# A change to a kernel

A Trainium2 kernel in raw Bass. Each change is traced through the code before it is run; then its result is given, and at the end why.

## The inputs

The reference program's inputs, by name, type and shape:

~~~text
L0_attn_x: float32 [4, 512, 128]
L0_attn_Wq: float32 [128, 128]
L0_attn_bq: float32 [128]
L0_attn_Wk: float32 [128, 128]
L0_attn_bk: float32 [128]
L0_attn_Wv: float32 [128, 128]
L0_attn_bv: float32 [128]
L0_attn_Wo: float32 [128, 128]
L0_attn_bo: float32 [128]
L0_ffn_W_r: float32 [128, 128]
L0_ffn_W_k: float32 [128, 128]
L0_ffn_W_v: float32 [128, 128]
L0_ffn_mu_r: float32 [128]
L0_ffn_mu_k: float32 [128]
L0_c: float32 [4, 128]
L0_wmod: float32 [128, 768]
~~~

## The kernel

This version passes the check below. Parts that the changes do not touch are left out, as marked.

~~~python
import struct
from contextlib import ExitStack
import concourse.bass as bass
from concourse import mybir
F32 = mybir.dt.float32
BF16 = mybir.dt.bfloat16
ACT = mybir.ActivationFunctionType
ALU = mybir.AluOpType
AX = mybir.AxisListType
P = 128
EPS = 1e-5
GATE_FLOOR = 0.25
MASKED = -1e30
ONES = struct.unpack("<f", struct.pack("<I", 0x3F803F80))[0]
def adaln_block(nc, x, Wq, bq, Wk, bk, Wv, bv, Wo, bo, W_r, W_k, W_v, mu_r, mu_k, c, wmod, out):
    B, S, E = x.shape
    D = 8
    NT = S // P
    BLK = 64
    NB = S // BLK
    REACH = P // BLK
    WIN = 2 * REACH + 1
    PAIRS = E // D // 2
    GP = 4
    NG = PAIRS // GP
    NGROUPS = B * NG
    STEPS = NGROUPS * NB
    PARTS = 3
    PRODUCTS = [(0, 0), (0, 1), (0, 2), (1, 0), (1, 1), (2, 0)]
    MAX_ROW = len(PRODUCTS)
    VW = 32
    RING = 4
    LAG = 1
    UNITS = GP * NB // 2
    WARM = 20, 7, 5, 42
    WARM_BETWEEN = 2
    WARM_ROWS = 6
    OPENING = UNITS - 1
    CAUGHT_UP = [[(UNITS - 1, UNITS), (UNITS + 1,)], [(UNITS + 2,), (UNITS + 3,)], [(UNITS + 6,), (UNITS + 7,)]]
    BETWEEN = UNITS + 4, UNITS + 5
    EXTRA = 12, 13
    ORDER = {(False, False, False): (3, 2), (False, False, True): (1, 2), (False, True, False): (3, 1), (False, True, True): (2, 0),
             (True, False, False): (2, 2), (True, False, True): (1, 2), (True, True, False): (3, 1), (True, True, True): (1, 2)}
    assert E == P and S % P == 0 and NG * GP == PAIRS and GP * VW == P
    STATS, DEVIATION, NORMAL, NORMAL_END, TURN, Q, K, V, Q_END, K_END = range(10)
    PREPARE_AT = {2: [9, 11, 12, 13, 14, 15, 17, 19, 16, 18], 3: [15, 16, 19, 20, 22, 23, 25, 32, 24, 27]}
    (COLUMNS, SPREAD, SIZE, FLOOR, SPREAD_END, SIZE_END, FLOOR_END, BIAS, TURN_WEIGHTS, GATED, FOLD, FOLD_END) = range(12)
    GATES_AT = [2, 3, 4, 5, 6, 7, 8, 9, 9, 10, 28, 30]
    (OUT_TURN, OUT, STATS2, DEVIATION2, NORMAL2, NORMAL2_END, TURN2, DIFFERENCE, MIX_GATE, MIX_KEY, GATE, KEY, SQUARE,
     VALUE, SUM) = range(15)
    FINISH_AT = {0: [20, 21, 22, 23, 26, 27, 28, 29, 30, 31, 31, 33, 33, 35, 36],
                 1: [36, 38, 39, 40, 41, 42, 44, 45, 46, 47, 47, 49, 49, 52, 53],
                 2: [51, 53, 54, 54, 55, 55, 57, 58, 58, 58, 60, 61, 61, 63, 64]}
    MOVES_AT = {1: [(5, Q, 1), (6, K, 1), (7, Q_END, 1), (9, K_END, 1)],
                2: [(15, Q, 0), (17, Q_END, 0), (18, K, 0), (19, K_END, 0), (20, Q, 1), (21, Q_END, 1), (22, K, 1), (23, K_END, 1)],
                3: [(24, Q, 0), (26, Q_END, 0), (27, K, 0), (28, K_END, 0), (29, Q, 1), (30, Q_END, 1), (31, K, 1), (32, K_END, 1)]}
    COPIES_AT = {2: 10, 3: 11}
    ROWS_FROM = 3 * P
    HALF = NT // 2
    FINISHES = [(0, 0, NT), (1, 0, NT), (2, 0, NT), (3, 0, HALF), (3, HALF, NT)]
    HURRIED = B - 2
    TAIL = [(3, OUT_TURN), (3, OUT), (4, OUT_TURN), (3, STATS2), (3, DEVIATION2), (4, OUT), (4, STATS2), (4, DEVIATION2),
            (3, NORMAL2), (3, TURN2), (4, NORMAL2), (3, GATE), (4, TURN2), (3, KEY), (3, SQUARE), (4, GATE), (4, KEY),
            (4, SQUARE), (3, VALUE), (3, SUM), (4, VALUE), (4, SUM)]
    WARM_END = {(4, OUT): 14, (3, TURN2): 4}
    TILES_TO = [NT, 2 * NT, 3 * NT, 3 * NT + HALF, 4 * NT]
    ctx = ExitStack()
    with ctx:
        def sb(name, shape, dt=F32):
            return ctx.enter_context(nc.sbuf_tensor(name, shape, dt))
        def sem(name):
            return ctx.enter_context(nc.semaphore(name))
        pe, dve, act, pool, sp = nc.tensor, nc.vector, nc.scalar, nc.gpsimd, nc.sync
        xt = sb("xt", [P, B * NT, E])
        w_in = sb("w_in", [P, 7, E])
        wqk = sb("wqk", [P, 2, E])
        wT = sb("wT", [P, 7, E])
        wo_gated = sb("wo_gated", [P, B, E])
# ... lines 79 to 86 left out
        siluT = sb("siluT", [P, B])
        modT = sb("modT", [P, 4, B])
        g_sign = sb("g_sign", [P, 2, B * E])
        gates = sb("gates", [P, B, 2, E])
# ... lines 91 to 94 left out
        band = sb("band", [P, 4, BLK], BF16)
        minus_half = sb("minus_half", [P, NT])
        fills = sb("fills", [P, 2])
        zero_col, ones_col = fills[:, 0:1], fills[:, 1:2]
        warm = sb("warm", [P, 1])
        stats = sb("stats", [P, 2, NT, 6])
# ... lines 101 to 123 left out
        gate_r = sb("gate_r", [P, NT, E])
# ... lines 125 to 128 left out
        ps = ctx.enter_context(nc.psum_tensor("ps", [P, 4, 2, 512], F32))
        ps_sum = ps[:, 3, 1, :]
# ... lines 131 to 137 left out
        MIX, SMALL, COPIES = 4 * 16, 5 * 16, 4 * 16
        MOVES = len(PRODUCTS) * 16
        OUTS = len(FINISHES) * 16
        slot_full = [sem(f"slot_full{n}") for n in range(4)]
        PLACE = {}
# ... lines 143 to 164 left out
        def full(*key):
            slot, bank, count = PLACE[key]
            return slot_full[slot], count
        def bank_of(*key):
            slot, bank, count = PLACE[key]
            return ps[:, slot, bank, :]
        def slot_of(*key):
            return ps[:, PLACE[key][0], :, :]
        def window(i):
            lo, hi = max(i - REACH, 0), min(i + REACH + 1, NB)
            return lo, hi, BLK * (lo - i + REACH), BLK * (hi - i + REACH)
        def group(n):
            return divmod(n, NG)
        def max_units(s, half):
            if s < len(CAUGHT_UP):
                return list(CAUGHT_UP[s][half])
            first = UNITS + 4 + 2 * (s - 1) + half + sum(s > extra for extra in EXTRA)
            return [u for u in range(first, first + 1 + (half and s in EXTRA)) if u < NGROUPS * UNITS]
        def split_at(s):
            return [(n, h) for n in range(1, NGROUPS) for h in range(2) if s == NB * (n - 1) + 3 + 4 * h - ((n, h) > (2, 0))]
        def turned_at(s, half):
            return [] if half else split_at(s - 1)
        def opening_at(q):
            return {2: [TURN], 5: [V], 12: [Q]}.get(q, [])
        def preparing_at(s):
            return [(1, stage) for at, stage in enumerate((K, Q_END, K_END)) if s == at] + [(b, stage) for b, steps in PREPARE_AT.items() for stage, at in enumerate(steps) if s == at]
        def moving_at(s):
            return [(b, stage, g) for b, moves in MOVES_AT.items() for at, stage, g in moves if s == at]
        def gating_at(s):
            return [stage for stage, at in enumerate(GATES_AT) if s == at]
        def finishing_at(s):
            return [(f, stage) for f, steps in FINISH_AT.items() for stage, at in enumerate(steps) if s == at]
        def passing_at(s):
            return bool({stage for b, stage in preparing_at(s) if b > 1} & {TURN, Q, K, V} or normalised_at(s)
                        or set(gating_at(s)) & {COLUMNS, SPREAD, SPREAD_END, TURN_WEIGHTS}
                        or {stage for f, stage in finishing_at(s)} & {OUT_TURN, OUT, TURN2, GATE, KEY, VALUE})
        def order_at(s):
            if s % NB == LAG or not max_units(s, 1):
                return 3, 2
            return ORDER[tuple(passing_at(t) for t in (s - 1, s, s + 1))]
        def normalised_at(s):
            found = [(n, 0, NT) for n in range(NGROUPS - 1) if s == NB * (n + 1) + 2 + (n == NGROUPS - 2)]
            return found + [(NGROUPS - 1, 0, HALF)] * (s == STEPS - 1)
        def ended_at(s):
            n, i = divmod(s, NB)
            if n == NGROUPS - 1 and i == NB // 2 - 1 + REACH:
                return [(n, 0, HALF)]
            return [(n, HALF if n == NGROUPS - 1 else 0, NT)] * (i == NB - 1)
        FULL_HIGH = slice(1, WIN, WIN - 2), slice(0, 3, 2)
        LOW_HIGH = slice(0, WIN, WIN - 1), slice(1, 3)
        LOW_FULL = slice(0, WIN - 1, WIN - 2), slice(1, 4, 2)
        LOW, HIGH = (slice(0, 1), slice(1, 2)), (slice(WIN - 1, WIN), slice(2, 3))
        def edges(i):
            return HIGH if i < REACH else LOW if i >= NB - REACH else LOW_HIGH
        def words(t):
            return t.rearrange("p a s -> p (a s)").bitcast(F32)
        def first_norm(b):
            if b == 1:
                return mean_var1[:, :, :], rstd1[:, :], xn1[:, :, :]
            return mean_var[:, 0, :, :], rstd[:, 0, :], xn[:, 0, :, :]
        def pe_program():
# ... lines 226 to 234 left out
            def unit(*key):
                slot = units[0] % 3
                units[0] += 1
                return ps[:, slot, :, :], place(key, slot, (0, 1))
            def bank(*key, at=(3, 0), roomy=False):
                slot, n = divmod(spare[0] % 6, 2) if roomy else at
                spare[0] += roomy
                return ps[:, slot, n, :], place(key, slot, (n,))
            def keep_warm(times, to):
                for t in range(times):
                    pe.transpose(to[:, 0:P], identF[:, :], identF[:, :])
            def turn_first(b, at=(3, 0)):
                pe.wait_ge(xn_set, NT * (b + 1))
                to, filled = bank("xnT", b, at=at)
                for t in range(NT):
                    e = pe.transpose(to[:, t * P:(t + 1) * P], first_norm(b)[2][:, t, :], identF[:, :])
                e.then_inc(filled)
            def project(b, k, at=(3, 0)):
                if k == 0:
                    pe.wait_ge(hT_set, b + 1)
                    if b == 0:
                        pe.wait_ge(wqk_set, 2)
                to, filled = bank("qk", b, k, at=at)
                pe.matmul(to, wqk[:, k, :], hT[:, b % 2, :], start=True, stop=True).then_inc(filled)
            def project_v(b, at=(3, 0)):
                if b == 0:
                    pe.wait_ge(v_w_in, 16)
                to, filled = bank("v", b, at=at)
                for i in range(NB):
                    for m in range(2):
                        e = pe.matmul(to[BLK * m:BLK * (m + 1), BLK * i:BLK * (i + 1)], hT[:, b % 2, BLK * i:BLK * (i + 1)],
                                      w_in[:, 2, :].rearrange("c (p m d) -> c m p d", m=2, d=D)[:, m, :, :],
                                      start=True, stop=True)
                e.then_inc(filled)
            def prepare(b, stage):
                if stage == TURN:
                    turn_first(b)
                elif stage in (Q, K):
                    project(b, stage - Q, at=(3, 1) if (b, stage) == (1, K) else (3, 0))
                elif stage == V:
                    project_v(b)
            def masked_in_place(to, m, half, masks):
                where, kinds = masks
                wide = to[BLK * half:BLK * (half + 1), m, 0:WIN * BLK].rearrange("p (w s) -> p w s", w=WIN)
                half_rows = slice(BLK * m, BLK * (m + 1))
                pe.matmul(wide[:, where, :], identB[half_rows, half_rows], band[half_rows, kinds, :], start=True, stop=False,
                          skip_group_check=True)
# ... lines 282 to 310 left out
            def turn_maxima(n, h, to):
                pe.wait_ge(parts_set, 2 * n + h + 1)
                return pe.transpose(to[0:2 * PARTS * GP * NB // 4, 0:P // 2].bitcast(BF16),
                                    max_parts[:, h, :, :, :, :].rearrange("p i m c a -> p (i m c a)"), identB[:, :])
# ... lines 315 to 355 left out
            def normalise(n, t0, t1):
                pe.wait_ge(sums_out, n + 1 + (t0 > 0))
                to, filled = bank("sums", n, t0, roomy=t0 > 0)
                for t in range(t0, t1):
                    e = pe.transpose(to[:, t * P:(t + 1) * P], sums_T[:, n % 2, t * P:(t + 1) * P], identF[:, :])
                e.then_inc(filled)
            def gate(stage):
                if stage == COLUMNS:
                    pe.wait_ge(wmod_rest_in, 16)
                    to, filled = bank("mod2")
                    for k, j in enumerate((3, 4)):
                        e = pe.matmul(to[:, k * B:(k + 1) * B], wmod_sb[:, j * E:(j + 1) * E], siluT[:, :], start=True, stop=True)
                    e.then_inc(filled)
                elif stage in (SPREAD, SPREAD_END):
                    k = (stage - SPREAD) // (SPREAD_END - SPREAD)
                    to, filled = bank("gates", k)
                    for t in range(2):
                        b = 2 * k + t
                        e = pe.matmul(to[:, t * 2 * E:(t + 1) * 2 * E], siluT[:, b:b + 1].to_broadcast([P, P]),
                                      wmod_sb[:, :].rearrange("p (k e) -> p k e", k=6)[:, 2::3, :], start=True, stop=True)
                    e.then_inc(filled)
                elif stage == TURN_WEIGHTS:
                    pe.wait_ge(mix_in, MIX)
                    to, filled = bank("mixes")
                    for k in range(3):
                        e = pe.transpose(to[:, k * E:(k + 1) * E], w_in[:, 4 + k, :], identF[:, :])
                    e.then_inc(filled)
            def finish(f, stage):
                b, t0, t1 = FINISHES[f]
                if stage == OUT_TURN:
                    pe.wait_ge(o_set, NG * b + NG + (t0 > 0))
                    to, filled = bank("o", f, roomy=b == B - 1)
                    for t in range(t0, t1):
                        e = pe.transpose(to[:, t * P:(t + 1) * P], o_tok[:, t, :], identF[:, :])
                    e.then_inc(filled)
                elif stage == OUT:
                    pe.wait_ge(oT_set, f + 1)
                    if f == 0:
                        pe.wait_ge(gated_set, 2)
                    to, filled = bank("wo", f, roomy=b == B - 1)
                    for t in range(t0, t1):
                        e = pe.matmul(to[:, t * P:(t + 1) * P], o_T[:, t * P:(t + 1) * P], wo_gated[:, b, :],
                                      start=True, stop=True)
                    e.then_inc(filled)
                elif stage == TURN2:
                    pe.wait_ge(xn2_set, TILES_TO[f])
                    to, filled = bank("xn2T", f, roomy=b == B - 1)
                    for t in range(t0, t1):
                        e = pe.transpose(to[:, t * P:(t + 1) * P], xn[:, 1, t, :], identF[:, :])
                    e.then_inc(filled)
                elif stage == GATE:
                    pe.wait_ge(h2_set, f + 1)
                    if f == 0:
                        pe.wait_ge(wT_set, 3)
                    if b < B - 1:
                        pe.wait_ge(mixed_set, 2 * f + 1)
                    else:
                        pe.wait_ge(wT_set, 7)
                    to, filled = bank("r", f, roomy=b == B - 1)
                    for t in range(t0, t1):
                        if b < B - 1:
                            e = pe.matmul(to[:, t * P:(t + 1) * P], mixed[:, 0, t * P:(t + 1) * P], wT[:, 5, :],
                                          start=True, stop=True)
                        for before in range(2 if b == B - 1 else 0):
                            e = pe.matmul(to[:, t * P:(t + 1) * P], h2[:, 1 - before + t * P:1 - before + (t + 1) * P],
                                          wT[:, before, :], start=before == 0, stop=before == 1, skip_group_check=True)
                    e.then_inc(filled)
                elif stage == KEY:
                    if b < B - 1:
                        pe.wait_ge(mixed_set, 2 * f + 2)
                    to, filled = bank("k2", f, roomy=b == B - 1)
                    if b < B - 1:
                        e = pe.matmul(to, wT[:, 6, :], mixed[:, 1, :], start=True, stop=True)
                    for before in range(2 if b == B - 1 else 0):
                        e = pe.matmul(to[:, P * t0:P * t1], wT[:, 2 + before, :], h2[:, 1 - before + P * t0:1 - before + P * t1],
                                      start=before == 0, stop=before == 1)
                    e.then_inc(filled)
                elif stage == VALUE:
                    pe.wait_ge(sq_set, f + 1)
                    to, filled = bank("v2", f, roomy=b == B - 1)
                    for t in range(t0, t1):
                        e = pe.matmul(to[:, t * P:(t + 1) * P], k_sq[:, t * P:(t + 1) * P], wv_gated[:, b, :],
                                      start=True, stop=True)
                    e.then_inc(filled)
            pe.wait_ge(identF_set, 1)
            keep_warm(WARM[0], ps_sum)
            pe.wait_ge(silu_set, 1)
            to, filled = bank("c", at=(0, 0))
            pe.transpose(to[:, 0:B], c_tmp[:, 1, :], identF[0:B, 0:B]).then_inc(filled)
            keep_warm(WARM[1], ps_sum)
            pe.wait_ge(siluT_set, 1)
            pe.wait_ge(wmod_in, 16)
            to, filled = bank("mod", at=(0, 1))
            for k in range(2):
                e = pe.matmul(to[:, k * B:(k + 1) * B], wmod_sb[:, k * E:(k + 1) * E], siluT[:, :], start=True, stop=True)
            e.then_inc(filled)
            turn_first(0, at=(1, 1))
            pe.wait_ge(small_in, SMALL)
            pe.wait_ge(turned_set, 1)
            to, filled = bank("cols", at=(1, 0))
            pe.transpose(to[:, 0:2], rows_turned[:, :], identF[0:2, 0:2])
            pe.transpose(to[:, 8:13], rows[:, :], identF[0:5, 0:5]).then_inc(filled)
            keep_warm(WARM[2], ps_sum)
            project(0, 0, at=(2, 0))
            project(0, 1, at=(2, 1))
            project_v(0, at=(3, 1))
            keep_warm(WARM[3], ps[:, 3, 0, :])
            def passing(s):
                for b, stage in preparing_at(s):
                    if b > 1:
                        prepare(b, stage)
                for stage in gating_at(s):
                    gate(stage)
                for f, stage in finishing_at(s):
                    finish(f, stage)
                for n, t0, t1 in normalised_at(s):
                    normalise(n, t0, t1)
            def first_rows(h):
                to, filled = bank("rows", 0, h)
                turn_maxima(0, h, to[:, ROWS_FROM:]).then_inc(filled)
# ... lines 476 to 481 left out
            prepare(1, K)
            for s in range(STEPS + LAG):
                if s == REACH:
                    for q in BETWEEN:
                        max_scores(q)
                    pe.wait_ge(rows_out, 2)
                    keep_warm(WARM_ROWS, ps[:, 3, 0, :])
                sums_behind, passing_behind = order_at(s)
                for unit_of_step in range(4):
# ... lines 491 to 507 left out
        def act_program():
            def modulated(b):
                if b == 0:
                    act.wait_ge(modT_set, 2)
                elif b >= 2:
                    act.wait_ge(*full("v", b - 2))
                act.wait_ge(*full("xnT", b))
                act.activation(hT[:, b % 2, :], bank_of("xnT", b), ACT.Identity, bias=modT[:, 0, b:b + 1],
                               scale=modT[:, 1, b:b + 1]).then_inc(hT_set)
            def split_first(b, k):
                if k == 0 and b == 0:
# ... lines 519 to 529 left out
                if b:
                    act.activation(qk32[:, k, :], made, ACT.Identity, bias=bias).then_inc(hi_set)
                act.activation(qk_parts_of[b % 2][:, k, 0, :], made, ACT.Identity, bias=bias).then_inc(hi_set)
            def split_second(b, k):
                act.wait_ge(rest_set, 2 * b + k + 1)
                act.copy(qk_parts_of[b % 2][:, k, 1, :], qk_rest[:, k, :]).then_inc(mid_set)
            def values(b):
                act.wait_ge(vals_set, 2 * (b + 1))
                act.wait_ge(*full("v", b))
                act.copy(vals[b][0:BLK, :, :, 0:D],
                         bank_of("v", b)[0:BLK, :].rearrange("p (i h d) -> p i h d", i=NB, d=D)).then_inc(v0_set)
                if b < 2:
                    act.copy(vals[b][BLK:P, :, :, 16:16 + D],
                             bank_of("v", b)[BLK:P, :].rearrange("p (i h d) -> p i h d", i=NB, d=D)).then_inc(v1_set)
            def prepare(b, stage):
                if stage == TURN:
                    modulated(b)
                elif stage in (Q, K):
                    split_first(b, stage - Q)
                elif stage == V:
                    values(b)
                elif stage in (Q_END, K_END):
                    split_second(b, stage - Q_END)
            def move_maxima(n, h):
# ... lines 554 to 556 left out
                act.wait_ge(*full("rows", n, h))
                act.copy(max_rows[:, h, :], bank_of("rows", n, h)[0:2 * PARTS * GP * NB // 4, ROWS_FROM:ROWS_FROM + P // 2].bitcast(BF16)).then_inc(rows_out)
            def exp_scores(s, half):
                lo, hi, c0, c1 = window(s % NB)
# ... lines 561 to 563 left out
                act.activation(probs[:, s % RING, half::2, c0:c1], slot_of("exp", s, half)[:, :, c0:c1], ACT.Exp).then_inc(probs_set)
            def sums(n, t0, t1, s):
                if n >= 2:
                    act.wait_ge(*full("sums", n - 2, 0))
                act.wait_ge(pv_done, s + 1)
                act.copy(sums_T[:, n % 2, P * t0:P * t1], ps_sum[:, P * t0:P * t1]).then_inc(sums_out)
            def gate(stage):
                if stage == TURN_WEIGHTS:
                    act.wait_ge(cols_set, 5)
                    act.wait_ge(*full("mixes"))
                    act.copy(wT[:, 4, :], bank_of("mixes")[:, 2 * E:3 * E]).then_inc(wT_set)
                    for k in range(2):
                        act.copy(wT[:, 5 + k, :], bank_of("mixes")[:, k * E:(k + 1) * E]).then_inc(wT_set)
                elif stage in (FOLD, FOLD_END):
                    k = (stage - FOLD) // (FOLD_END - FOLD)
                    act.wait_ge(wT_set, 3)
                    for before in range(2):
                        act.activation(wT[:, 2 * k + before, :], wT[:, 5 + k, :], ACT.Identity,
                                       scale=cols[:, 3 + k + 2 * before:4 + k + 2 * before]).then_inc(wT_set)
            def finish(f, stage):
                b, t0, t1 = FINISHES[f]
                ts, columns = slice(t0, t1), slice(P * t0, P * t1)
                before = min(f - 1, 2)
                if stage == OUT_TURN:
                    if f:
                        act.wait_ge(*full("wo", before))
                    act.wait_ge(*full("o", f))
                    act.activation(o_T[:, columns], bank_of("o", f)[:, columns], ACT.Identity, bias=cols[:, 2:3],
                                   scale=2.0).then_inc(oT_set)
                elif stage == TURN2:
                    if f == 0:
                        act.wait_ge(h2_zero, 1)
                        act.wait_ge(mod2_set, 2)
                    else:
                        act.wait_ge(mixed_set, 2 * min(f, B - 1))
                    act.wait_ge(*full("xn2T", f))
                    act.activation(h2[:, 1 + P * t0:1 + P * t1], bank_of("xn2T", f)[:, columns], ACT.Identity,
                                   bias=modT[:, 2, b:b + 1], scale=modT[:, 3, b:b + 1]).then_inc(h2_set)
                elif stage == GATE:
                    if f:
                        act.wait_ge(y_set, before + 1)
                    act.wait_ge(*full("r", f))
                    act.activation(gate_r[:, ts, :].rearrange("p t e -> p (t e)"), bank_of("r", f)[:, columns], ACT.Tanh,
                                   scale=0.5).then_inc(r_set)
                elif stage == KEY:
                    if f:
                        act.wait_ge(x2_set, before + 1)
                    act.wait_ge(*full("k2", f))
                    act.activation(k_relu[:, columns], bank_of("k2", f)[:, columns], ACT.Relu).then_inc(relu_set)
                elif stage == SQUARE:
                    if f:
                        act.wait_ge(*full("v2", before))
                    act.wait_ge(relu_set, f + 1)
                    act.square(k_sq[:, columns], k_relu[:, columns]).then_inc(sq_set)
# ... lines 618 to 640 left out
            for s in range(STEPS + LAG + 1):
                if s == STEPS - NB + LAG:
                    sums(NGROUPS - 2, 0, NT, s - LAG - 1)
                if s < STEPS:
                    exp_scores(s, 0)
                if s == 1:
                    move_maxima(0, 1)
                    place_maxima(act, 0, 1)
                for n, h in turned_at(s, 0):
                    move_maxima(n, h)
                for n, t0, t1 in ended_at(s - LAG - 1) if s > LAG else []:
                    if t1 == NT and n != NGROUPS - 2:
                        sums(n, t0, t1, s - LAG - 1)
                if s < STEPS:
                    exp_scores(s, 1)
                for n, h in turned_at(s, 1):
# ... lines 657 to 661 left out
                for f, stage in finishing_at(s):
                    finish(f, stage)
            for f, stage in TAIL:
                finish(f, stage)
        def dve_program():
            steps = [0]
            def step(instruction):
                instruction.then_inc(dve_steps)
                steps[0] += 1
            def deviation(source, at, u, mv, made):
                for t, tile in zip(at, source):
                    step(dve.bn_stats(stats[:, u, t, :], xt[:, tile, :]))
                dve.wait_ge(dve_steps, steps[0])
                for t in at:
                    dve.bn_aggr(mv[:, t, :], stats[:, u, t, :]).then_inc(made)
            def first_deviation(b, t0, t1):
                if t0 == 0:
                    dve.wait_ge(x_in[b], 16)
                    if b >= 2:
                        dve.wait_ge(rstd_set, b)
                        dve.wait_ge(xn_set, NT * b)
                mv, rs, to = first_norm(b)
                deviation(range(NT * b + t0, NT * b + t1), range(t0, t1), 0, mv, var_set)
            def normal(tiles, at, mv, rs, to, made):
                for t, tile in zip(at, tiles):
                    dve.tensor_scalar(to[:, t, :], xt[:, tile, :], mv[:, t, 0:1], rs[:, t:t + 1],
                                      ALU.subtract, ALU.mult).then_inc(made)
            def first_normal(b):
                dve.wait_ge(rstd_set, b + 1)
                mv, rs, to = first_norm(b)
                normal(range(NT * b, NT * (b + 1)), range(NT), mv, rs, to, xn_set)
            def rest_of(k):
                dve.wait_ge(hi_set, k + 1)
                dve.scalar_tensor_tensor(qk_rest[:, k, :], bank_of("qk", 0, k), cols[:, k:k + 1],
                                         qk_parts_of[0][:, k, 0, :], ALU.add, ALU.subtract).then_inc(rest_set)
            def low_of(k):
                dve.wait_ge(mid_set, k + 1)
                dve.tensor_tensor(qk_parts_of[0][:, k, 2, :], qk_rest[:, k, :], qk_parts_of[0][:, k, 1, :],
                                  ALU.subtract).then_inc(lo_set)
            def values(b):
                dve.wait_ge(v0_set, b + 1)
                dve.tensor_copy(vals[b][BLK:P, :, :, 16:16 + D],
                                bank_of("v", b)[BLK:P, :].rearrange("p (i h d) -> p i h d", i=NB, d=D)).then_inc(v1_set)
            def prepare(b, stage):
                if stage in (STATS, DEVIATION):
                    first_deviation(b, HALF * (stage - STATS), HALF * (stage - STATS + 1))
            def maxima(q):
                n, u = divmod(q, UNITS)
# ... lines 710 to 717 left out
                dve.tensor_reduce(neg_max[:, n % 2, h, blk, :, pp], slot_of("max", q)[:, :, BLK * w0:BLK * (w1 + 1)], AX.X,
                                  ALU.max, negate=True).then_inc(neg_max_set)
            def sums(n, t0, t1, s):
                dve.wait_ge(*full("sums", n - 2, 0))
                dve.wait_ge(pv_done, s + 1)
                dve.tensor_copy(sums_T[:, n % 2, P * t0:P * t1], ps_sum[:, P * t0:P * t1]).then_inc(sums_out)
            def normalise(n, t0, t1):
                b, g = group(n)
                ts, nt = slice(t0, t1), t1 - t0
                if n and g == 0:
                    dve.wait_ge(*full("o", b - 1))
                dve.wait_ge(*full("sums", n, t0))
                turned = bank_of("sums", n, t0)[:, P * t0:P * t1].rearrange("p (t h w) -> p t h w", t=nt, w=16)
                step(dve.reciprocal(inv[:, n % 2, ts, :], turned[:, :, :, D]))
                dve.wait_ge(dve_steps, steps[0])
                dst = o_tok[:, ts, :].rearrange("p t (g h d) -> p t g h d", g=NG, d=D)[:, :, g, :, :]
                dve.tensor_tensor(dst, turned[:, :, :, 0:D],
                                  inv[:, n % 2, ts, :].unsqueeze(3).to_broadcast([P, nt, 2 * GP, D]), ALU.mult).then_inc(o_set)
            def gate(stage):
                if stage == COLUMNS:
                    dve.wait_ge(*full("mod2"))
                    made = bank_of("mod2")[:, 0:2 * B].rearrange("p (k b) -> p k b", k=2)
                    dve.tensor_copy(modT[:, 2:3, :], made[:, 0:1, :]).then_inc(mod2_set)
                    dve.tensor_scalar(modT[:, 3:4, :], made[:, 1:2, :], 1.0, None, ALU.add).then_inc(mod2_set)
                elif stage in (SPREAD, SPREAD_END):
                    k = (stage - SPREAD) // (SPREAD_END - SPREAD)
                    dve.wait_ge(*full("gates", k))
                    dve.tensor_scalar(g_sign[:, k, :], bank_of("gates", k), 0.0, 0.5, ALU.is_ge, ALU.subtract).then_inc(g_set)
                elif stage in (SIZE, SIZE_END):
                    k = (stage - SIZE) // (SIZE_END - SIZE)
                    dve.wait_ge(g_set, 2 * k + 1)
                    dve.scalar_tensor_tensor(g_size[:, k, :], g_sign[:, k, :], 2.0, bank_of("gates", k), ALU.mult, ALU.mult).then_inc(g_set)
                elif stage in (FLOOR, FLOOR_END):
                    k = (stage - FLOOR) // (FLOOR_END - FLOOR)
                    dve.wait_ge(g_set, 2 * k + 2)
                    dve.scalar_tensor_tensor(g_size[:, k, :], g_size[:, k, :], GATE_FLOOR, g_sign[:, k, :], ALU.max, ALU.mult).then_inc(gates_set)
            def finish(f, stage):
                b, t0, t1 = FINISHES[f]
                ts, columns = slice(t0, t1), slice(P * t0, P * t1)
                hurried, before = b >= HURRIED, min(f - 1, 2)
                xb = xt[:, NT * b + t0:NT * b + t1, :]
                if stage == OUT:
                    dve.wait_ge(biased, b + 1)
                    dve.wait_ge(*full("wo", f))
                    dve.tensor_tensor(xb, bank_of("wo", f)[:, columns].rearrange("p (t e) -> p t e", e=E), xb,
                                      ALU.add).then_inc(x1_set)
                elif stage == STATS2:
                    if f:
                        dve.wait_ge(rstd2_set, before + 1)
                        dve.wait_ge(xn2_set, TILES_TO[before])
                    dve.wait_ge(x1_set, f + 1)
                    end = t1 if hurried else HALF
                    deviation(range(NT * b + t0, NT * b + end), range(t0, end), 1, mean_var[:, 1, :, :], var2_set)
                elif stage == DEVIATION2 and not hurried:
                    deviation(range(NT * b + HALF, NT * b + t1), range(HALF, t1), 1, mean_var[:, 1, :, :], var2_set)
                elif stage == NORMAL2 and hurried:
                    dve.wait_ge(*full("xn2T", before))
                    dve.wait_ge(rstd2_set, f + 1)
                    normal(range(NT * b + t0, NT * b + t1), range(t0, t1), mean_var[:, 1, :, :], rstd[:, 1, :], xn[:, 1, :, :], xn2_set)
                elif stage == DIFFERENCE and b < B - 1:
                    if f:
                        dve.wait_ge(*full("v2", f - 1))
                    dve.wait_ge(h2_set, f + 1)
                    dve.tensor_tensor(h2_diff[:, :], h2[:, 0:S], h2[:, 1:1 + S], ALU.subtract).then_inc(diff_set)
                elif stage in (MIX_GATE, MIX_KEY) and b < B - 1:
                    k = stage - MIX_GATE
                    if f:
                        dve.wait_ge(*full("k2", f - 1))
                    dve.wait_ge(diff_set, f + 1)
                    dve.scalar_tensor_tensor(mixed[:, k, :], h2_diff[:, :], cols[:, 5 + k:6 + k], h2[:, 1:1 + S],
                                             ALU.mult, ALU.add).then_inc(mixed_set)
                elif stage == VALUE:
                    if f:
                        dve.wait_ge(x2_set, before + 1)
                    dve.wait_ge(*full("v2", f))
                    dve.scalar_tensor_tensor(y2[:, ts, :].rearrange("p t e -> p (t e)"),
                                             gate_r[:, ts, :].rearrange("p t e -> p (t e)"), 1.0, bank_of("v2", f)[:, columns],
                                             ALU.add, ALU.mult).then_inc(y_set)
                elif stage == SUM and hurried:
                    dve.wait_ge(y_set, f + 1)
                    dve.tensor_tensor(xb, xb, y2[:, ts, :], ALU.add).then_inc(x2_set)
            dve.memset(h2[:, 0:1], 0.0).then_inc(h2_zero)
            first_deviation(0, 0, NT)
            dve.wait_ge(c_tanh, 1)
            dve.scalar_tensor_tensor(c_tmp[:, 1, :], c_tmp[:, 0, :], 1.0, c_sb[:, :], ALU.add, ALU.mult).then_inc(silu_set)
            first_normal(0)
            dve.wait_ge(*full("c"))
            dve.tensor_scalar(siluT[:, :], bank_of("c")[:, 0:B], 0.5, None, ALU.mult).then_inc(siluT_set)
            dve.wait_ge(qk_w_in, 32)
            for k, scale in enumerate((D ** -0.5, 1.0)):
                dve.tensor_scalar(wqk[:, k, :].rearrange("c (a d p) -> c a d p", a=P // (GP * D), d=D),
                                  w_in[:, k, :].rearrange("c (a p d) -> c a d p", p=GP, d=D), scale, None,
                                  ALU.mult).then_inc(wqk_set)
            dve.wait_ge(*full("mod"))
            dve.tensor_copy(modT[:, 0, :], bank_of("mod")[:, 0:B]).then_inc(modT_set)
            dve.tensor_scalar(modT[:, 1, :], bank_of("mod")[:, B:2 * B], 1.0, None, ALU.add).then_inc(modT_set)
            dve.wait_ge(*full("cols"))
            dve.tensor_scalar(cols[:, 0:1], bank_of("cols")[:, 0:1], D ** -0.5, None, ALU.mult).then_inc(cols_set)
            dve.tensor_copy(cols[:, 1:2], bank_of("cols")[:, 1:2]).then_inc(cols_set)
            dve.tensor_scalar(cols[:, 2:3], bank_of("cols")[:, 10:11], 2.0, None, ALU.mult).then_inc(cols_set)
            dve.tensor_copy(cols[:, 3:5], bank_of("cols")[:, 11:13]).then_inc(cols_set)
            dve.tensor_scalar(cols[:, 5:7], bank_of("cols")[:, 11:13], -1.0, 1.0, ALU.mult, ALU.add).then_inc(cols_set)
            first_deviation(1, 0, NT)
            dve.wait_ge(identF_set, 1)
            dve.tensor_copy(identB[:, :], identF[:, :]).then_inc(identB_set)
            dve.wait_ge(cols_set, 2)
            rest_of(0)
            rest_of(1)
            low_of(0)
            low_of(1)
            first_normal(1)
            for q in range(OPENING):
                maxima(q)
                for stage in opening_at(q):
                    prepare(1, stage)
            for s in range(STEPS + LAG):
                for q in BETWEEN if s == REACH else ():
                    maxima(q)
                for q in max_units(s, 0):
                    maxima(q)
                for b, stage in preparing_at(s):
                    prepare(b, stage)
                for stage in gating_at(s):
                    gate(stage)
                for f, stage in finishing_at(s):
                    finish(f, stage)
                for n, t0, t1 in ended_at(s - LAG - 1) if s > LAG else []:
                    if t1 < NT:
                        sums(n, t0, t1, s - LAG - 1)
                for n, t0, t1 in normalised_at(s):
                    normalise(n, t0, t1)
                for q in max_units(s, 1):
                    maxima(q)
                for b, stage in preparing_at(s):
                    if stage == V:
                        values(b)
            normalise(NGROUPS - 1, HALF, NT)
            for f, stage in TAIL:
                finish(f, stage)
        def pool_program():
            steps = [0]
            def step(instruction):
                instruction.then_inc(pool_steps)
                steps[0] += 1
            def inverse_deviation(to, variance, made):
                step(pool.tensor_scalar(to, variance, EPS, None, ALU.add))
                pool.wait_ge(pool_steps, steps[0])
                pool.tensor_tensor(to, to, minus_half[:, 0:to.shape[1]], ALU.pow).then_inc(made)
            def normal(u, b, t0, t1, made):
                for t in range(t0, t1):
                    pool.tensor_scalar(xn[:, u, t, :], xt[:, NT * b + t, :], mean_var[:, u, t, 0:1], rstd[:, u, t:t + 1],
                                       ALU.subtract, ALU.mult).then_inc(made)
            def rest_of(b, k):
                pool.wait_ge(hi_set, 4 * b + 2 * k)
                pool.tensor_tensor(qk_rest[:, k, :], qk32[:, k, :], qk_parts_of[b % 2][:, k, 0, :],
                                   ALU.subtract).then_inc(rest_set)
            def low_of(b, k):
                pool.wait_ge(mid_set, 2 * b + k + 1)
                pool.tensor_tensor(qk_parts_of[b % 2][:, k, 2, :], qk_rest[:, k, :], qk_parts_of[b % 2][:, k, 1, :],
                                   ALU.subtract).then_inc(lo_set)
            def first_inverse(b):
                pool.wait_ge(var_set, NT * (b + 1))
                mv, rs, to = first_norm(b)
                inverse_deviation(rs, mv[:, :, 1], rstd_set)
            def prepare(b, stage):
                if stage == DEVIATION:
                    first_inverse(b)
                elif stage == NORMAL:
                    pool.wait_ge(rstd_set, b + 1)
                    pool.wait_ge(*full("xnT", 0 if b == 2 else b - 1))
                    normal(0, b, 0, HALF, xn_set)
                elif stage == NORMAL_END:
                    normal(0, b, HALF, NT, xn_set)
                elif stage in (Q, K):
                    rest_of(b, stage - Q)
                elif stage in (Q_END, K_END):
                    low_of(b, stage - Q_END)
            def split_maxima(n, h):
# ... lines 896 to 899 left out
                pool.wait_ge(neg_max_set, UNITS * n + UNITS // 2 * (h + 1))
                step(pool.tensor_copy(parts[0], nm))
                pool.wait_ge(pool_steps, steps[0])
                step(pool.tensor_tensor(rest, nm, parts[0], ALU.subtract))
                pool.wait_ge(pool_steps, steps[0])
                step(pool.tensor_copy(parts[1], rest))
                pool.wait_ge(pool_steps, steps[0])
                pool.tensor_tensor(parts[2], rest, parts[1], ALU.subtract).then_inc(parts_set)
            def clear_vals(b):
# ... lines 909 to 918 left out
            def gate(stage):
                if stage == BIAS:
                    pool.wait_ge(bo_in, 16)
                    pool.wait_ge(gates_set, 2)
                    pool.tensor_scalar(bo_rows[:, :], bo_rows[:, :], 2.0, None, ALU.mult).then_inc(gates_set)
                    pool.wait_ge(gates_set, 3)
                    pool.tensor_tensor(bo_gated[:, :, :], gates[:, :, 0, :], bo_rows[:, :].unsqueeze(1).to_broadcast([P, B, E]),
                                       ALU.mult).then_inc(bo_set)
                elif stage == GATED:
                    pool.wait_ge(wT_set, 1)
                    pool.wait_ge(mix_in, MIX)
                    pool.tensor_tensor(wo_gated[:, :, :], gates[:, :, 0, :], w_in[:, 3, :].unsqueeze(1).to_broadcast([P, B, E]),
                                       ALU.mult).then_inc(gated_set)
                    pool.tensor_tensor(wv_gated[:, :, :], gates[:, :, 1, :], wT[:, 4, :].unsqueeze(1).to_broadcast([P, B, E]),
                                       ALU.mult).then_inc(gated_set)
            def add_bias(b):
                xb = xt[:, NT * b:NT * (b + 1), :]
                pool.wait_ge(xn_set, NT * (b + 1))
                pool.wait_ge(bo_set, 1)
                pool.tensor_tensor(xb, xb, bo_gated[:, b, :].unsqueeze(1).to_broadcast([P, NT, E]), ALU.add).then_inc(biased)
            def finish(f, stage):
                b, t0, t1 = FINISHES[f]
                hurried, before = b >= HURRIED, min(f - 1, 2)
                xb = xt[:, NT * b:NT * (b + 1), :]
                if stage == OUT_TURN and b < B - 1:
                    add_bias(b)
                elif stage == DEVIATION2:
                    if f:
                        pool.wait_ge(xn2_set, TILES_TO[before])
                    pool.wait_ge(var2_set, TILES_TO[f])
                    inverse_deviation(rstd[:, 1, t0:t1], mean_var[:, 1, t0:t1, 1], rstd2_set)
                elif stage == NORMAL2 and not hurried:
                    pool.wait_ge(rstd2_set, f + 1)
                    if f:
                        pool.wait_ge(*full("xn2T", f - 1))
                    normal(1, b, 0, HALF, xn2_set)
                elif stage == NORMAL2_END and not hurried:
                    normal(1, b, HALF, NT, xn2_set)
                elif stage == SUM and not hurried:
                    pool.wait_ge(y_set, f + 1)
                    pool.tensor_tensor(xb, xb, y2[:, :, :], ALU.add).then_inc(x2_set)
            pool.memset(identF[:, :], 0.0).then_inc(zeroed)
            pool.memset(minus_half[:, :], -0.5).then_inc(half_set)
            pool.memset(fills[:, 0:1], 0.0).then_inc(half_set)
            pool.memset(fills[:, 1:2], ONES).then_inc(half_set)
# ... lines 964 to 1015 left out
        def moved(queue, to, b, g, r, k, part, arrived):
            queue.dma_start(to[r:P:D, GP * g:GP * (g + 1), :],
                            qk_parts_of[b % 2][BLK * g:BLK * (g + 1), k, part, :]).then_inc(arrived, 16)
# ... lines 1019 to 1032 left out
        def copy_constants(queue, b):
            for ops in (q_ops, k_ops):
                for r in range(MAX_ROW, D):
                    queue.dma_start(ops[b][r:P:D, :, :], ops[0][D - 1:P:D, :, :]).then_inc(copied_in[b], 16)
        def sp_program():
            def load_x(b):
                sp.dma_start(xt[:, NT * b:NT * (b + 1), :], x[b].rearrange("(t p) e -> p t e", p=P)).then_inc(x_in[b], 16)
# ... lines 1040 to 1050 left out
            def store(f):
                b, t0, t1 = FINISHES[f]
                sp.wait_ge(x2_set, f + 1)
                sp.dma_start(out[b].rearrange("(t p) e -> p t e", p=P)[:, t0:t1, :],
                             xt[:, NT * b + t0:NT * b + t1, :]).then_inc(out_done, 16)
# ... lines 1056 to 1098 left out
_INS = ['L0_attn_x', 'L0_attn_Wq', 'L0_attn_bq', 'L0_attn_Wk', 'L0_attn_bk', 'L0_attn_Wv', 'L0_attn_bv',
        'L0_attn_Wo', 'L0_attn_bo', 'L0_ffn_W_r', 'L0_ffn_W_k', 'L0_ffn_W_v', 'L0_ffn_mu_r', 'L0_ffn_mu_k',
        'L0_c', 'L0_wmod']
def kernel(**inputs):
# ... lines 1103 to 1108 left out
    for name in _INS:
        a = _np.ascontiguousarray(inputs[name])
        arrays[f"in_{name}_dram"] = a
        args.append(nc.dram_tensor(f"in_{name}_dram", a.shape, _mybir.dt.from_np(a.dtype), kind="ExternalInput").ap())
    shape = inputs['L0_attn_x'].shape
    args.append(nc.dram_tensor("out_0_dram", shape, _mybir.dt.float32, kind="ExternalOutput").ap())
# ... lines 1115 to 1118 left out
~~~

## The check

Each version is built for the chip and then run in the instruction-level simulator with its race detector on. The run must end, and the outputs must be finite and agree with the reference within bounds. A version can fail by a data race, a semaphore race, a deadlock, NaN or inf, wrong values, a read of memory that it has not written, or a refusal by the build. The simulator fills memory that was never written with NaN and refuses most reads of bytes that still belong to an earlier tile.

## Change 1, to the kernel above

~~~diff
--- before.py
+++ after.py
@@ -32,7 +32,7 @@
     RING = 4
     LAG = 1
     UNITS = GP * NB // 2
-    WARM = 20, 7, 5, 42
+    WARM = 8, 8, 7, 0, 44
     WARM_BETWEEN = 2
     WARM_ROWS = 6
     OPENING = UNITS - 1
@@ -50,7 +50,8 @@
      VALUE, SUM) = range(15)
     FINISH_AT = {0: [20, 21, 22, 23, 26, 27, 28, 29, 30, 31, 31, 33, 33, 35, 36],
                  1: [36, 38, 39, 40, 41, 42, 44, 45, 46, 47, 47, 49, 49, 52, 53],
-                 2: [51, 53, 54, 54, 55, 55, 57, 58, 58, 58, 60, 61, 61, 63, 64]}
+                 2: [51, 53, 54, 54, 55, 55, 57, 58, 58, 58, 60, 61, 61, 63, 64],
+                 3: [STEPS]}
     MOVES_AT = {1: [(5, Q, 1), (6, K, 1), (7, Q_END, 1), (9, K_END, 1)],
                 2: [(15, Q, 0), (17, Q_END, 0), (18, K, 0), (19, K_END, 0), (20, Q, 1), (21, Q_END, 1), (22, K, 1), (23, K_END, 1)],
                 3: [(24, Q, 0), (26, Q_END, 0), (27, K, 0), (28, K_END, 0), (29, Q, 1), (30, Q_END, 1), (31, K, 1), (32, K_END, 1)]}
@@ -59,10 +60,11 @@
     HALF = NT // 2
     FINISHES = [(0, 0, NT), (1, 0, NT), (2, 0, NT), (3, 0, HALF), (3, HALF, NT)]
     HURRIED = B - 2
-    TAIL = [(3, OUT_TURN), (3, OUT), (4, OUT_TURN), (3, STATS2), (3, DEVIATION2), (4, OUT), (4, STATS2), (4, DEVIATION2),
-            (3, NORMAL2), (3, TURN2), (4, NORMAL2), (3, GATE), (4, TURN2), (3, KEY), (3, SQUARE), (4, GATE), (4, KEY),
-            (4, SQUARE), (3, VALUE), (3, SUM), (4, VALUE), (4, SUM)]
+    TAIL = [(3, OUT), (4, OUT_TURN), (3, STATS2), (3, DEVIATION2), (4, OUT), (4, STATS2), (4, DEVIATION2), (3, NORMAL2),
+            (3, TURN2), (4, NORMAL2), (3, KEY), (4, TURN2), (3, SQUARE), (3, GATE), (4, KEY), (4, SQUARE), (3, VALUE),
+            (4, GATE), (3, SUM), (4, VALUE), (4, SUM)]
     WARM_END = {(4, OUT): 14, (3, TURN2): 4}
+    VARIANCES, VARIANCES2 = [1, 2, 4, 6], [2, 4, 5, 6, 7]
     TILES_TO = [NT, 2 * NT, 3 * NT, 3 * NT + HALF, 4 * NT]
     ctx = ExitStack()
     with ctx:
@@ -244,9 +246,12 @@
                 for t in range(times):
                     pe.transpose(to[:, 0:P], identF[:, :], identF[:, :])
             def turn_first(b, at=(3, 0)):
-                pe.wait_ge(xn_set, NT * (b + 1))
+                if b:
+                    pe.wait_ge(xn_set, NT * (b + 1))
                 to, filled = bank("xnT", b, at=at)
                 for t in range(NT):
+                    if b == 0:
+                        pe.wait_ge(xn_set, t + 1)
                     e = pe.transpose(to[:, t * P:(t + 1) * P], first_norm(b)[2][:, t, :], identF[:, :])
                 e.then_inc(filled)
             def project(b, k, at=(3, 0)):
@@ -423,6 +428,9 @@
                 elif stage == KEY:
                     if b < B - 1:
                         pe.wait_ge(mixed_set, 2 * f + 2)
+                    else:
+                        pe.wait_ge(h2_set, f + 1)
+                        pe.wait_ge(wT_set, 7)
                     to, filled = bank("k2", f, roomy=b == B - 1)
                     if b < B - 1:
                         e = pe.matmul(to, wT[:, 6, :], mixed[:, 1, :], start=True, stop=True)
@@ -449,17 +457,18 @@
             for k in range(2):
                 e = pe.matmul(to[:, k * B:(k + 1) * B], wmod_sb[:, k * E:(k + 1) * E], siluT[:, :], start=True, stop=True)
             e.then_inc(filled)
+            keep_warm(WARM[2], ps_sum)
             turn_first(0, at=(1, 1))
             pe.wait_ge(small_in, SMALL)
             pe.wait_ge(turned_set, 1)
             to, filled = bank("cols", at=(1, 0))
             pe.transpose(to[:, 0:2], rows_turned[:, :], identF[0:2, 0:2])
             pe.transpose(to[:, 8:13], rows[:, :], identF[0:5, 0:5]).then_inc(filled)
-            keep_warm(WARM[2], ps_sum)
+            keep_warm(WARM[3], ps_sum)
             project(0, 0, at=(2, 0))
             project(0, 1, at=(2, 1))
             project_v(0, at=(3, 1))
-            keep_warm(WARM[3], ps[:, 3, 0, :])
+            keep_warm(WARM[4], ps[:, 3, 0, :])
             def passing(s):
                 for b, stage in preparing_at(s):
                     if b > 1:
@@ -673,7 +682,10 @@
                     step(dve.bn_stats(stats[:, u, t, :], xt[:, tile, :]))
                 dve.wait_ge(dve_steps, steps[0])
                 for t in at:
-                    dve.bn_aggr(mv[:, t, :], stats[:, u, t, :]).then_inc(made)
+                    step(dve.bn_aggr(mv[:, t, :], stats[:, u, t, :]))
+                dve.wait_ge(dve_steps, steps[0])
+                variances = mv[:, at[0]:at[-1] + 1, 1]
+                dve.tensor_scalar(variances, variances, EPS, None, ALU.add).then_inc(made)
             def first_deviation(b, t0, t1):
                 if t0 == 0:
                     dve.wait_ge(x_in[b], 16)
@@ -789,6 +801,7 @@
                 elif stage == VALUE:
                     if f:
                         dve.wait_ge(x2_set, before + 1)
+                    dve.wait_ge(r_set, f + 1)
                     dve.wait_ge(*full("v2", f))
                     dve.scalar_tensor_tensor(y2[:, ts, :].rearrange("p t e -> p (t e)"),
                                              gate_r[:, ts, :].rearrange("p t e -> p (t e)"), 1.0, bank_of("v2", f)[:, columns],
@@ -797,20 +810,20 @@
                     dve.wait_ge(y_set, f + 1)
                     dve.tensor_tensor(xb, xb, y2[:, ts, :], ALU.add).then_inc(x2_set)
             dve.memset(h2[:, 0:1], 0.0).then_inc(h2_zero)
-            first_deviation(0, 0, NT)
             dve.wait_ge(c_tanh, 1)
             dve.scalar_tensor_tensor(c_tmp[:, 1, :], c_tmp[:, 0, :], 1.0, c_sb[:, :], ALU.add, ALU.mult).then_inc(silu_set)
-            first_normal(0)
+            first_deviation(0, 0, NT)
             dve.wait_ge(*full("c"))
             dve.tensor_scalar(siluT[:, :], bank_of("c")[:, 0:B], 0.5, None, ALU.mult).then_inc(siluT_set)
+            dve.wait_ge(*full("mod"))
+            dve.tensor_copy(modT[:, 0, :], bank_of("mod")[:, 0:B]).then_inc(modT_set)
+            dve.tensor_scalar(modT[:, 1, :], bank_of("mod")[:, B:2 * B], 1.0, None, ALU.add).then_inc(modT_set)
+            first_normal(0)
             dve.wait_ge(qk_w_in, 32)
             for k, scale in enumerate((D ** -0.5, 1.0)):
                 dve.tensor_scalar(wqk[:, k, :].rearrange("c (a d p) -> c a d p", a=P // (GP * D), d=D),
                                   w_in[:, k, :].rearrange("c (a p d) -> c a d p", p=GP, d=D), scale, None,
                                   ALU.mult).then_inc(wqk_set)
-            dve.wait_ge(*full("mod"))
-            dve.tensor_copy(modT[:, 0, :], bank_of("mod")[:, 0:B]).then_inc(modT_set)
-            dve.tensor_scalar(modT[:, 1, :], bank_of("mod")[:, B:2 * B], 1.0, None, ALU.add).then_inc(modT_set)
             dve.wait_ge(*full("cols"))
             dve.tensor_scalar(cols[:, 0:1], bank_of("cols")[:, 0:1], D ** -0.5, None, ALU.mult).then_inc(cols_set)
             dve.tensor_copy(cols[:, 1:2], bank_of("cols")[:, 1:2]).then_inc(cols_set)
@@ -841,9 +854,9 @@
                     gate(stage)
                 for f, stage in finishing_at(s):
                     finish(f, stage)
-                for n, t0, t1 in ended_at(s - LAG - 1) if s > LAG else []:
+                for n, t0, t1 in ended_at(s - LAG) if s >= LAG else []:
                     if t1 < NT:
-                        sums(n, t0, t1, s - LAG - 1)
+                        sums(n, t0, t1, s - LAG)
                 for n, t0, t1 in normalised_at(s):
                     normalise(n, t0, t1)
                 for q in max_units(s, 1):
@@ -851,8 +864,9 @@
                 for b, stage in preparing_at(s):
                     if stage == V:
                         values(b)
+            finish(*TAIL[0])
             normalise(NGROUPS - 1, HALF, NT)
-            for f, stage in TAIL:
+            for f, stage in TAIL[1:]:
                 finish(f, stage)
         def pool_program():
             steps = [0]
@@ -860,9 +874,7 @@
                 instruction.then_inc(pool_steps)
                 steps[0] += 1
             def inverse_deviation(to, variance, made):
-                step(pool.tensor_scalar(to, variance, EPS, None, ALU.add))
-                pool.wait_ge(pool_steps, steps[0])
-                pool.tensor_tensor(to, to, minus_half[:, 0:to.shape[1]], ALU.pow).then_inc(made)
+                pool.tensor_tensor(to, variance, minus_half[:, 0:to.shape[1]], ALU.pow).then_inc(made)
             def normal(u, b, t0, t1, made):
                 for t in range(t0, t1):
                     pool.tensor_scalar(xn[:, u, t, :], xt[:, NT * b + t, :], mean_var[:, u, t, 0:1], rstd[:, u, t:t + 1],
@@ -876,7 +888,7 @@
                 pool.tensor_tensor(qk_parts_of[b % 2][:, k, 2, :], qk_rest[:, k, :], qk_parts_of[b % 2][:, k, 1, :],
                                    ALU.subtract).then_inc(lo_set)
             def first_inverse(b):
-                pool.wait_ge(var_set, NT * (b + 1))
+                pool.wait_ge(var_set, VARIANCES[b])
                 mv, rs, to = first_norm(b)
                 inverse_deviation(rs, mv[:, :, 1], rstd_set)
             def prepare(b, stage):
@@ -945,7 +957,7 @@
                 elif stage == DEVIATION2:
                     if f:
                         pool.wait_ge(xn2_set, TILES_TO[before])
-                    pool.wait_ge(var2_set, TILES_TO[f])
+                    pool.wait_ge(var2_set, VARIANCES2[f])
                     inverse_deviation(rstd[:, 1, t0:t1], mean_var[:, 1, t0:t1, 1], rstd2_set)
                 elif stage == NORMAL2 and not hurried:
                     pool.wait_ge(rstd2_set, f + 1)
~~~

### Trace

1. The diff in order.
- `WARM` grows to five counts, one of them 0.
- `FINISH_AT` gains `3: [STEPS]`. `TAIL` loses `(3, OUT_TURN)` and puts KEY before GATE.
- `VARIANCES` and `VARIANCES2` are new wait counts.
- `turn_first(0)` waits on `xn_set` tile by tile.
- PE KEY for the last batch waits on `h2_set` and `wT_set`.
- A `keep_warm` into `ps_sum` moves ahead of `turn_first(0)`.
- `deviation` steps `bn_aggr`, then adds EPS in place with one increment of `made`.
- DVE VALUE waits on `r_set`. The DVE opening is reordered.
- DVE `sums` of the first half of the last group comes one step earlier. `finish(*TAIL[0])` goes before the last `normalise`.
- Pool drops its EPS add and its `pool_steps` wait, and uses the new counts.

2. Sizes. `FINISHES` gives B=4, and E=128 gives PAIRS=8, NG=2, NGROUPS=8. The existing schedule entries up to 64 fit S=512: NT=4, NB=8, STEPS=64, UNITS=16, HALF=2. `STEPS` is defined above `FINISH_AT`.

3. WARM. Uses are WARM[0] to WARM[4], and the 0 gives an empty loop. The moved transposes write `ps_sum` on PE before `project_v(0, at=(3, 1))`, also PE. The Trainium skill (TensorE page) says matmuls complete in program order, and nobody reads that bank until "v" is full. Closed.

4. New counts. Is one increment per `deviation` call matched? First norm: b=0 one call, b=1 one (`first_deviation(1, 0, NT)`), b=2 and b=3 two each (STATS, DEVIATION), so 1, 2, 4, 6. Second norm: f=0 and f=1 have two calls each, f=2 to f=4 are hurried with one each: 2, 4, 5, 6, 7. Both lists agree.

5. The in-place EPS add. `step(dve.bn_aggr(...))` then `dve.wait_ge(dve_steps, steps[0])` precedes the read, so the same-engine read-after-write has its semaphore. `at` is a range, so `at[0]:at[-1]+1` covers exactly the tiles, 0:2, 2:4 or 0:4. Tiles of f=3 and f=4 are disjoint. The mean in column 0 is untouched, and its readers wait on `rstd_set` or `rstd2_set`, behind the new increment. EPS is added once, since Pool's add is gone.

6. Pool's `pow`. `to` and `variance` have the same [P, n] shape, fp32 in SBUF, and `minus_half[:, 0:n]` matches. `variance` is ordered by `var_set`. Does the removed `pool_steps` wait also order the `minus_half` memset? The memset increments `half_set`; whether Pool waits on it lies in lines 964-1015, left out. The lines shown give no proof either way. Each Q7 core handles its own 16 partitions of both instructions in order, so the data itself is per-core ordered. This stays a small risk. Overwriting `rstd` is safe: DVE waited `xn_set` NT*b before making the variance, and Pool waits `xn2_set` for the second norm.

7. The opening on DVE. Order: `c_tanh`, silu, stats of x, "c", siluT, "mod", modT, `first_normal(0)`, wqk, "cols". PE: silu, "c", siluT, "mod", `turn_first(0)`, "cols". "mod" needs nothing from `first_normal`, and "cols" comes after it on both engines. `rstd_set` 1 needs Pool after `var_set` 1; Pool's opening is left out, but its shown `first_inverse(0)` needs only the statistics. No cycle is seen. `c_sb` is still read behind `c_tanh`.

8. `turn_first(0)` waits `xn_set` 1, 2, 3, 4. DVE alone raises these, tile by tile, in order; b=1 normals come later on the same engine. Tile t is read after its own increment.

9. `sums(7, 0, HALF)` on DVE. `ended_at(61)` has i=5, so it fires at s=62 with argument 61, where the old code fired at 63 with 61: the `pv_done` wait of 62 is unchanged. Is the earlier place a deadlock? `weighted_sums(61)` belongs to PE step 62, which needs ACT's probabilities but no later DVE work; DVE step 62 has no other finish stage. Is it a bank conflict with `weighted_sums(62)`? At s=63 `max_units` is empty (its first index is 147, above 127), so `order_at` gives sums behind unit 3 and passing behind unit 2. By those names passing(63) precedes the sums, and `normalise(7, 0)` there waits `sums_out` 8, which needs the DVE read finished. The loop body is partly left out, but the printed order supports this.

10. `sums_out` mix-ups. ACT's ninth increment waits `pv_done` 64, behind PE's wait for 8. The DVE eighth is behind PE step 62, after the wait for 7 at step 59. No wait can be met by the wrong increment.

11. OUT_TURN of f=3 at s=64. PE runs to s=64, DVE to 64, ACT to 65, so each meets it once. PE waits `o_set` 8, raised by DVE `normalise(7, 0, HALF)` at step 63 from "sums" filled in passing(63). The bank is roomy (slot 0, bank 0), last held by a unit; `place` is left out, but it is the same routine that guards reuse of every slot. ACT waits "wo" 2 and "o" 3, then at s=65 does `sums(7, HALF, NT)`. `weighted_sums(63)` on PE step 64 does not need that ACT work. Pool's OUT_TURN branch skips b=3.

12. DVE after the loop: `finish(3, OUT)` waits "wo" 3 and `biased` 4, then normalises the last half. PE's "wo" 3 needs `oT_set` 4 only; "o" 4 needs `o_set` 9 and follows "wo" 3 in `TAIL`. If PE's last `normalise` stands before the tail, it needs `sums_out` 9 from ACT, which is free of DVE's OUT. No cycle in either position.

13. Tail, PE order: wo3, o4, wo4, xn2T3, k2_3, xn2T4, r3, k2_4, v2_3, r4, v2_4. ACT order: o4, TURN2 3, KEY 3, TURN2 4, SQUARE 3, GATE 3, KEY 4, SQUARE 4, GATE 4. DVE does NORMAL2 3 and 4 before VALUE 3. Each producer comes before its consumer:
- k2_3 follows `h2_set` 4.
- v2_3 follows `sq_set` 4, after SQUARE 3.
- v2_4 follows SQUARE 4.
With six roomy banks, k2_3 reuses o3's bank, xn2T4 and r3 those of wo3 and the last sums (which takes which depends on where the last `normalise` stands), v2_3 wo4's, all read earlier.

14. KEY before GATE: KEY now carries its own `h2_set` f+1 and `wT_set` 7 (3+2+2 increments). f=4 writes h2 columns 257 to 512 while r3 reads 0 to 256, so the late GATE 3 is undisturbed. VALUE used to get `gate_r` through the ACT order; the new `dve.wait_ge(r_set, f + 1)` closes that, and for f=0 to 2 GATE precedes VALUE in the schedule.

15. Weighing. The riskiest new accesses are DVE's earlier read of `ps_sum`, closed by `pe.wait_ge(sums_out, n + 1 + (t0 > 0))` ahead of the next sums, and VALUE's read of `gate_r`, closed by the `r_set` wait. What remains is the unseen order of `minus_half`, a possible race only. The forecast is a pass.

Verdict before the run: it passes the check (chance of passing: 82 in 100).

### Result

The version passed the check.

## Why change 1 passed

A near version failed with a data race:

~~~text
RaceCondition: Single-core race (core 0)
READ(gate_r) without proper synchronization with prior op WRITE(gate_r) which is Activation instruction #222, but this READ is only synchronized with Activation instructions through #221.
Prior Instruction I-3813 : ACT Activation wait:S[slot_full1]>=91 out=[dt.float32@gate_r_set:[[512, 128], [1, 256]]] in=[dt.float32@ps_set+1024:[[4096, 128], [1, 256]], 0, 0.5, 0] func=ActivationFunctionType.Tanh  update:S[r_set]++1
[cut]
~~~

From that version to this one:

~~~diff
--- before.py
+++ after.py
@@ -802,4 +802,5 @@
                     if f:
                         dve.wait_ge(x2_set, before + 1)
+                    dve.wait_ge(r_set, f + 1)
                     dve.wait_ge(*full("v2", f))
                     dve.scalar_tensor_tensor(y2[:, ts, :].rearrange("p t e -> p (t e)"),
~~~

The most exposed place is DVE's VALUE in the tail, which reads `gate_r`. ACT writes it in GATE. The new `TAIL` puts `(3, SQUARE)` ahead of `(3, GATE)`. PE's VALUE waits only `pe.wait_ge(sq_set, f + 1)`, so a full "v2" bank proves that SQUARE 3 has finished and says nothing of the Tanh queued after it. `dve.wait_ge(r_set, f + 1)` closes this: for f=3 it asks for 4, which only the fourth GATE raises.

The near version lacks only that line. Its message has a READ of `gate_r` synchronized through Activation #221, while the write is #222. The write is a Tanh of 256 columns from the start of a 512-wide row, so it is GATE 3; its source `ps_set+1024` is slot 1, bank 0, the bank the tail order gives r3. #221 is likely SQUARE 3, and the reader likely VALUE 3; the printed message names neither.

In the kernel before the change `(3, GATE)` stood ahead of `(3, SQUARE)`. The Trainium skill's TensorE page gives ScalarE a strict FIFO, so there the wait on "v2" covered the Tanh too. The rule is from the code and the message: a semaphore raised by a compute instruction covers its engine's compute work only up to the instruction that raises it.

On a chip. No chip run of this version is shown, and a pass in the simulator leaves that open.

The trace in hindsight. The forecast was right. Step 14 decided it: it saw that `gate_r` had been covered by ACT order and that the `r_set` wait replaces this. Recounted and holding: 1, 2, 4, 6 and 2, 4, 5, 6, 7 in step 4; index 147 in step 9; `sums_out` 8 and 9 in step 10. The message's slot 1, bank 0 agrees with the bank the tail order gives r3. The pass settles, for the checker, step 6's doubt over `minus_half`. Steps 7, 9, 11, 12 and 13 leaned partly on left-out lines: Pool's opening, the place of `weighted_sums`, `place`, and where PE's last `normalise` stands.

To carry over. When a reordered tail moves one producer behind another on the same engine, check each consumer that had been covered only by the later producer's semaphore, and look for a direct wait on the moved one.
